# A change to a kernel

A Trainium2 kernel in Tile. Each change is traced through the code before it is run; then its result is given, and at the end why.

## The inputs

The reference program's inputs, by name, type and shape:

~~~text
x: float32 [3125, 256]
src: int32 [53125]
dst: int32 [53125]
L0_gnn_W1: float32 [256, 256]
L0_gnn_b1: float32 [256]
L0_gnn_W2: float32 [256, 256]
L0_gnn_b2: float32 [256]
L0_ffn_Wr: float32 [256, 8]
L0_ffn_br: float32 [8]
L0_ffn_ln_g: float32 [8, 256]
L0_ffn_ln_b: float32 [8, 256]
L0_ffn_W1: float32 [8, 256, 1024]
L0_ffn_b1: float32 [8, 1024]
L0_ffn_W2: float32 [8, 1024, 256]
L0_ffn_b2: float32 [8, 256]
L1_gnn_W: float32 [8, 256, 32]
L1_gnn_a: float32 [8, 160]
L1_ffn_gate_w: float32 [256, 16]
L1_ffn_gate_b: float32 [16]
L1_ffn_w1: float32 [16, 256, 512]
L1_ffn_b1: float32 [16, 512]
L1_ffn_w2: float32 [16, 512, 256]
L1_ffn_b2: float32 [16, 256]
L1_ffn_gamma: float32 [256]
L1_ffn_beta: float32 [256]
~~~

## The kernel

This version passes the check below. Parts that the changes do not touch are left out, as marked.

~~~python
from contextlib import ExitStack
import concourse.bass as bass
import concourse.tile as tile
from concourse import mybir
from concourse._compat import with_exitstack
F32 = mybir.dt.float32
BF16 = mybir.dt.bfloat16
F16 = mybir.dt.float16
I32 = mybir.dt.int32
AF = mybir.ActivationFunctionType
OP = mybir.AluOpType
AX = mybir.AxisListType
PSUM = bass.MemoryType.PSUM
DRAM = bass.MemoryType.DRAM
# ... lines 15 to 17 left out
N = 3125
D = 256
P = 125
NB = N // P
# ... lines 22 to 25 left out
HEADS = 8
HD = D // HEADS
ZW = D + 1
HW = D + HEADS
TG = T // 4
T2 = 464
NP = T2 // 2
# ... lines 33 to 35 left out
US = 256
@with_exitstack
def kernel_body(
# ... lines 39 to 56 left out
    f1_wr: bass.AP,
    f1_br: bass.AP,
    f1_w1: bass.AP,
    f1_b1: bass.AP,
    f1_w2: bass.AP,
    f1_b2: bass.AP,
# ... lines 63 to 65 left out
):
    nc = tc.nc
    V = nc.vector
    const = ctx.enter_context(tc.tile_pool(name="const", bufs=1))
    dram = ctx.enter_context(tc.tile_pool(name="dram", bufs=1, space=DRAM))
    small = ctx.enter_context(tc.tile_pool(name="small", bufs=4))
    srci = const.tile([P, EC], I32)
    nc.sync.dma_start(srci, src.rearrange("(p c) -> p c", c=EC))
    dsti = const.tile([P, EC], I32)
# ... lines 75 to 81 left out
    V.tensor_scalar(ident, diff, 0.0, None, op0=OP.is_equal)
    identb = const.tile([128, 128], BF16)
    V.tensor_scalar(identb, diff, 0.0, None, op0=OP.is_equal)
    row = const.tile([128, T2], F32)
    nc.gpsimd.iota(row, pattern=[[1, T2]], base=0, channel_multiplier=0,
                   allow_small_or_imprecise_dtypes=True)
    pcol = const.tile([128, 1], F32)
    nc.gpsimd.iota(pcol, pattern=[[0, 1]], base=0, channel_multiplier=1,
                   allow_small_or_imprecise_dtypes=True)
    minus_row = const.tile([128, 1], F32)
    V.tensor_scalar(minus_row, pcol, -1.0, -1.0, op0=OP.mult, op1=OP.add)
# ... lines 93 to 101 left out
    def layernorm(o, i, on_act=False):
        stats = small.tile([P, NB, 6], F32, name="stats", bufs=1)
        mv = small.tile([P, NB, 2], F32, name="mv", bufs=1)
        for b in range(NB):
            V.bn_stats(stats[:, b], i[:, b])
            V.bn_aggr(mv[:, b], stats[:, b])
        sd = small.tile([P, NB], F32, name="sd", bufs=1)
        nc.scalar.activation(sd, mv[:, :, 1], AF.Sqrt, bias=eps_t[:P])
        rs = small.tile([P, NB], F32, name="rs", bufs=1)
        V.reciprocal(rs, sd)
        if on_act:
            off = small.tile([P, NB], F32, name="off", bufs=1)
            V.scalar_tensor_tensor(off, mv[:, :, 0], -1.0, rs, op0=OP.mult, op1=OP.mult)
            for b in range(NB):
                nc.scalar.activation(o[:, b], i[:, b], AF.Identity, bias=off[:, b:b + 1],
                                     scale=rs[:, b:b + 1])
            return
        for b in range(NB):
            V.tensor_scalar(o[:, b], i[:, b], mv[:, b, 0:1], rs[:, b:b + 1],
                            op0=OP.subtract, op1=OP.mult)
    def transposed(psum, o, i):
# ... lines 123 to 125 left out
        nc.scalar.copy(o, pt)
    loc = const.tile([TE, T], F32)
    didx = const.tile([TE, T], I32)
    blk = const.tile([1, T], I32)
# ... lines 130 to 132 left out
    didx2 = const.tile([TE, T2], I32)
    loc2 = const.tile([TE, T2], F32)
    blk2 = const.tile([1, NP], I32)
    loc_dram = dram.tile([T2, TE], F16)
    pen_dram = dram.tile([T2, TE], BF16)
# ... lines 138 to 140 left out
    def gnn0_nodes(table):
        with tc.tile_pool(name="g0d", bufs=1) as dpool, \
                tc.tile_pool(name="g0dw", bufs=2) as work, \
                tc.tile_pool(name="g0dps", bufs=2, space=PSUM) as psum:
# ... lines 145 to 149 left out
            xn = dpool.tile([P, NB, D], F32)
            layernorm(xn, xa, on_act=True)
            nc.gpsimd.tensor_add(xa, xa, bias[:, None, :].to_broadcast([P, NB, D]))
# ... lines 153 to 155 left out
            for b in range(NB):
                xt = work.tile([128, 2, P], F32)
                transposed(psum, xt, xn[:, b])
# ... lines 159 to 161 left out
                both = own_z[b % 5]
                nc.scalar.copy(both[:, :2 * D], py)
                nc.sync.dma_start(table[b * P:(b + 1) * P, :], both[:, D:])
                nc.gpsimd.tensor_add(xa[:, b], xa[:, b], both[:, :D])
    table0 = dram.tile([N, ZW], F32)
    with tc.tile_pool(name="order", bufs=1) as pool, \
            tc.tile_pool(name="orderw", bufs=8) as work, \
            tc.tile_pool(name="order_ps", bufs=1, space=PSUM) as psum:
        iota = pool.tile([P, T], F16)
        V.tensor_copy(iota, row[:P, :T])
        srcf = pool.tile([P, EC], F32)
        V.tensor_copy(srcf, srci)
        quo_i = pool.tile([P, EC], I32)
        V.tensor_scalar(quo_i, srcf, 1.0 / P, None, op0=OP.mult)
# ... lines 176 to 178 left out
        V.scalar_tensor_tensor(rest, quo, -float(P), srcf, op0=OP.mult, op1=OP.add)
        neg = pool.tile([P, EC], F32)
        V.tensor_scalar(neg, rest, 0.0, None, op0=OP.is_lt)
        V.tensor_sub(quo, quo, neg)
        V.scalar_tensor_tensor(rest, neg, float(P), rest, op0=OP.mult, op1=OP.add)
        part_i = pool.tile([P, EC], I32)
        V.tensor_single_scalar(part_i, dsti, 9, op=OP.arith_shift_right)
        val = pool.tile([P, 2, EC], F32)
        V.tensor_scalar(rest, rest, 8.0, 8.0, op0=OP.mult, op1=OP.add)
        V.tensor_add(val[:, 0], rest, part_i)
        V.tensor_single_scalar(part_i, dsti, 511, op=OP.bitwise_and)
# ... lines 190 to 193 left out
        for k in range(NB):
            V.tensor_scalar(inb[:, k], quo, float(k), None, op0=OP.is_equal)
# ... lines 196 to 203 left out
        before = pool.tile([P, P], F32)
# ... lines 205 to 208 left out
        nc.tensor.matmul(p_before, before, per, start=True, stop=True)
# ... lines 210 to 213 left out
        tiles_i = pool.tile([128, NB], I32)
        V.tensor_copy(total, p_total)
        V.tensor_scalar(tiles_i, total, float(TE - 1), None, op0=OP.add)
        V.tensor_single_scalar(tiles_i, tiles_i, 7, op=OP.arith_shift_right)
# ... lines 218 to 220 left out
        V.tensor_tensor_scan(ends, tiles_f, tiles_f, 0.0, op0=OP.add, op1=OP.max)
        begin = pool.tile([P, NB], F32)
        V.tensor_sub(begin, ends[:P], tiles_f[:P])
        V.tensor_scalar(begin, begin, float(TE), -1.0, op0=OP.mult, op1=OP.add)
# ... lines 225 to 228 left out
        col_i = pool.tile([NB, 1], I32)
        V.tensor_scalar(col_i, p_col, float(TE - 1), None, op0=OP.add)
        V.tensor_single_scalar(col_i, col_i, 7, op=OP.arith_shift_right)
# ... lines 232 to 234 left out
        V.tensor_scalar(upto, diff[:NB, :NB], 0.0, None, op0=OP.is_ge)
# ... lines 236 to 240 left out
        V.tensor_scalar(past, row[:NB - 1, :T], ends_c[:NB - 1], None, op0=OP.is_ge)
# ... lines 242 to 251 left out
        for k in range(NB):
            V.scalar_tensor_tensor(cnt[:, k], cnt[:, k], begin[:, k:k + 1], inb[:, k],
                                   op0=OP.add, op1=OP.mult)
            nc.tensor.matmul(p_pos, ident[:P, :P], cnt[:, k], start=(k == 0), stop=(k == NB - 1))
        pos_i = pool.tile([P, EC], I32)
        V.tensor_copy(pos_i, p_pos)
        in_tile_i = pool.tile([P, EC], I32)
# ... lines 259 to 261 left out
        V.tensor_single_scalar(pos_i, pos_i, 7, op=OP.arith_shift_right)
# ... lines 263 to 266 left out
        for c in range(EC):
            here = work.tile([P, 2, TE], F16)
            V.tensor_scalar(here[:, 0], iota[:, :TE], in_tile[:, c:c + 1],
                            val[:, 0, c:c + 1], op0=OP.is_equal, op1=OP.mult)
# ... lines 271 to 275 left out
        code_i = pool.tile([TE, T], I32)
        V.tensor_copy(code_i, p_val[0])
        loc_i = pool.tile([TE, T], I32)
        V.tensor_single_scalar(loc_i, code_i, 3, op=OP.arith_shift_right)
        V.tensor_scalar(loc, loc_i, -1.0, None, op0=OP.add)
        V.tensor_single_scalar(code_i, code_i, 7, op=OP.bitwise_and)
        V.scalar_tensor_tensor(didx, code_i, 512.0, p_val[1], op0=OP.mult, op1=OP.add)
    def block_of(t):
        return nc.values_load(blk[0:1, t:t + 1], engines=[DVE], min_val=0, max_val=NB - 1,
                              skip_runtime_bounds_check_because="a sum of NB - 1 comparisons")
    def sources(pool, t0, g):
        s = pool.tile([TE, g, P], F32, name="s")
        V.tensor_tensor(s, loc[:, t0:t0 + g, None].to_broadcast([TE, g, P]),
                        row[:, None, :P].to_broadcast([TE, g, P]), op=OP.is_equal)
# ... lines 290 to 292 left out
    def gather(o, table, idx):
        nc.gpsimd.indirect_dma_start(
            out=o, out_offset=None, in_=table,
            in_offset=bass.IndirectOffsetOnAxis(ap=idx, axis=0))
    def whole(pool, o, i, shape, name):
        a = pool.tile(shape, I32, name=f"{name}a")
        V.tensor_copy(a, i)
        c = pool.tile(shape, I32, name=f"{name}c")
        V.tensor_single_scalar(c, a, TE - 1, op=OP.bitwise_and)
        V.tensor_single_scalar(a, a, 7, op=OP.arith_shift_right)
        V.tensor_copy(o[0], a)
        V.tensor_copy(o[1], c)
    def sort(pool, work, psum):
# ... lines 306 to 310 left out
        V.tensor_scalar(not_before, diff, 0.0, -1.0, op0=OP.is_le, op1=OP.mult)
        upto = pool.tile([TE, TE], F16, name="upto")
        V.tensor_scalar(upto, diff, 0.0, None, op0=OP.is_ge)
# ... lines 314 to 316 left out
        V.tensor_scalar(ident1, diff, 0.0, None, op0=OP.is_equal)
# ... lines 318 to 321 left out
        V.tensor_scalar(minus_loc, loc, -1.0, None, op0=OP.mult)
        iota = pool.tile([TE, T2], F16, name="iota16")
        V.tensor_copy(iota, row)
        target = pool.tile([TE, T], F32, name="target")
        V.tensor_scalar(target, didx, -float(N // 2), None, op0=OP.add)
        nowhere = pool.tile([TE, T], F32, name="nowhere")
        V.tensor_scalar(nowhere, loc, 0.0, float(TE * 512), op0=OP.is_lt, op1=OP.mult)
        same = [pool.tile([TG, T], F16, name=f"same{q}") for q in range(4)]
        prior = [pool.tile([TG, T], F16, name=f"prior{q}") for q in range(4)]
        for q in range(4):
            at = small.tile([TG, 1], F32, name="at", bufs=2)
            V.tensor_scalar(at, pcol[:TG], float(q * TG), None, op0=OP.add)
            V.tensor_scalar(same[q], blk_row[:TG], blk_col[:, q:q + 1], None, op0=OP.is_equal)
            V.scalar_tensor_tensor(prior[q], row[:TG, :T], at, same[q], op0=OP.is_gt, op1=OP.mult)
        def flags(t0):
            s = work.tile([TE, G, P], F16, name="s16")
            V.tensor_tensor(s, loc[:, t0:t0 + G, None].to_broadcast([TE, G, P]),
                            row[:, None, :P].to_broadcast([TE, G, P]), op=OP.is_equal)
# ... lines 340 to 350 left out
        pairs_i = pool.tile([128, NB], I32, name="pairs_i")
        V.tensor_scalar(pairs_i, total, float(2 * TE - 1), None, op0=OP.add)
        V.tensor_single_scalar(pairs_i, pairs_i, 8, op=OP.arith_shift_right)
# ... lines 354 to 356 left out
        V.tensor_tensor_scan(begin, pairs, pairs, 0.0, op0=OP.add, op1=OP.max)
        V.tensor_sub(begin, begin, pairs)
        V.tensor_scalar(begin, begin, float(2 * TE), None, op0=OP.mult)
        mine = pool.tile([TG, 4, NB], F16, name="mine")
        V.tensor_tensor(mine, blk_col[:, :, None].to_broadcast([TG, 4, NB]),
                        row[:TG, None, :NB].to_broadcast([TG, 4, NB]), op=OP.is_equal)
        at_begin = pool.tile([TG, 4, NB], F32, name="at_begin")
        V.tensor_mul(at_begin, mine, begin[:TG, None, :].to_broadcast([TG, 4, NB]))
# ... lines 365 to 367 left out
        for q in range(4):
# ... lines 369 to 374 left out
            V.tensor_scalar(deg, p_all, 1.0, None, op0=OP.mult)
# ... lines 376 to 388 left out
        def known():
# ... lines 390 to 396 left out
            own = upto_n[:, P - 1:P]
# ... lines 398 to 404 left out
            V.tensor_scalar(none, start, own, float(TE * 512), op0=OP.is_ge, op1=OP.mult)
# ... lines 406 to 421 left out
            V.tensor_scalar(tile_b, from_b, 1.0 / TE, None, op0=OP.mult)
            past = pool.tile([NB, T2], F16, name="past2")
            V.tensor_scalar(past, row[:NB], tile_b, None, op0=OP.is_ge)
# ... lines 425 to 430 left out
            V.tensor_add(end_b, from_b, own)
            is_b = pool.tile([NB, T2], F32, name="is_b")
            V.tensor_scalar(is_b, blkr[:NB], pcol[:NB], end_b, op0=OP.is_equal, op1=OP.mult)
# ... lines 434 to 441 left out
            V.tensor_tensor(valid, place, p_end, op=OP.is_lt)
# ... lines 443 to 446 left out
            V.tensor_scalar(pen, pen, 0.0, -BIG, op0=OP.is_gt, op1=OP.mult)
# ... lines 448 to 456 left out
            V.tensor_tensor_scan(in_block, before, keep, 0.0, op0=OP.add, op1=OP.mult)
# ... lines 458 to 465 left out
            V.scalar_tensor_tensor(on, before, 0.0, valid, op0=OP.is_equal, op1=OP.mult)
            V.tensor_mul(in_block, in_block, valid)
            V.scalar_tensor_tensor(loc2, on, float(P + 1), in_block, op0=OP.mult, op1=OP.max)
            V.scalar_tensor_tensor(blkr, blkr, float(P), in_block, op0=OP.mult, op1=OP.add)
# ... lines 470 to 478 left out
            for i, e in enumerate((0, TE - 1)):
                V.tensor_copy(edge_row[:, i], ident[:, e:e + 1].to_broadcast([TE, HEADS]))
# ... lines 481 to 485 left out
            for g in range(4):
                cols_g = slice(g * (T2 // 4), (g + 1) * (T2 // 4))
                for a, o, dt in ((in_block, loc_dram, F16), (pen, pen_dram, BF16)):
                    p_t = psum.tile([T2 // 4, TE], F32, name="p_misc")
                    nc.tensor.transpose(p_t, a[:, cols_g], ident)
                    rows = work.tile([T2 // 4, TE], dt, name=f"rows_{o.name}")
                    nc.scalar.copy(rows, p_t)
                    nc.sync.dma_start(o[cols_g], rows)
                yield
        def placed(t0, n):
            p_place = psum.tile([TE, n, 2], F32, name="p_place")
            for t1 in range(t0, t0 + n, G):
                s = work.tile([TE, G, P], F16, name="s_act")
                for j in range(G):
                    nc.scalar.activation(s[:, j], row[:, :P], AF.Abs,
                                         bias=minus_loc[:, t1 + j:t1 + j + 1])
                nc.scalar.activation(s, s, AF.Relu, scale=-1.0, bias=one)
                for h in range(0, G, 4):
# ... lines 504 to 507 left out
                    nc.scalar.copy(st, p_st)
                    p_like = psum.tile([TE, 4, TE], F32, name="p_like")
                    nc.tensor.matmul(p_like, ident1,
                                     not_before[:, None, :].to_broadcast([TE, 4, TE]),
# ... lines 512 to 516 left out
                    nc.scalar.activation(like, p_like, AF.Relu)
# ... lines 518 to 525 left out
            V.tensor_scalar(pos, p_place[:, :, 0], float(TE), None, op0=OP.mult)
# ... lines 527 to 533 left out
        def put(t0, n, parts):
            for t1 in range(t0, t0 + n, G):
                i = t1 - t0
                here = work.tile([TE, G, TE], F16, name="here2")
                V.tensor_tensor(here, parts[:, 1, i:i + G, None].to_broadcast([TE, G, TE]),
                                row[:, None, :TE].to_broadcast([TE, G, TE]), op=OP.is_equal)
                for j in range(G):
                    t = t1 + j
                    there = work.tile([TE, T2], F16, name="there2", bufs=6)
                    V.tensor_scalar(there, iota, parts[:, 0, i + j:i + j + 1],
                                    target[:, t:t + 1], op0=OP.is_equal, op1=OP.mult)
# ... lines 545 to 548 left out
        before = iter(())
        for t0 in range(0, T, B):
# ... lines 551 to 555 left out
            before = put(t0, B, parts)
        for _ in before:
            yield
        V.tensor_scalar(didx2, p_target, float(N // 2), None, op0=OP.add)
    def gnn0():
        with tc.tile_pool(name="g0", bufs=1) as pool, tc.tile_pool(name="g0w", bufs=3) as work, \
                tc.tile_pool(name="so", bufs=1) as so_pool, tc.tile_pool(name="sow", bufs=3) as so_work:
            acc = pool.tile([P, NB * ZW], F32)
            V.memset(acc, 0.0)
            G = 8
            with tc.tile_pool(name="g0ps", bufs=3, space=PSUM) as psum, \
                    tc.tile_pool(name="sops", bufs=1, space=PSUM) as so_psum:
# ... lines 568 to 570 left out
                for t0 in range(0, T, G):
                    s = sources(work, t0, G)
                    for j in range(G):
                        t = t0 + j
                        gz = work.tile([TE, ZW], F32, bufs=2 * G)
                        gather(gz, table0, didx[:, t:t + 1])
                        part = psum.tile([P, ZW], F32)
                        nc.tensor.matmul(part, s[:, j], gz, start=True, stop=True)
                        to_acc = acc[:, bass.ds(block_of(t) * ZW, ZW)]
# ... lines 580 to 586 left out
            accv = acc.rearrange("p (b f) -> p b f", f=ZW)
# ... lines 588 to 590 left out
            for b in range(NB):
                V.scalar_tensor_tensor(xa[:, b], accv[:, b, :D], rc[:, b:b + 1], xa[:, b],
                                       op0=OP.mult, op1=OP.add)
    def gnn1():
        table = dram.tile([N, HW], F32, name="table1")
        apart = dram.tile([NP, HW], F32, name="apart")
        tops = dram.tile([2, HEADS, NP], F32, name="tops")
        with tc.tile_pool(name="g1", bufs=1) as pool:
            acc = pool.tile([P, NB * HW], F32)
            nc.gpsimd.memset(acc, 0.0)
# ... lines 601 to 608 left out
            with tc.tile_pool(name="g1d", bufs=1) as dpool, \
                    tc.tile_pool(name="g1dw", bufs=3) as work, \
                    tc.tile_pool(name="g1dps", bufs=2, space=PSUM) as psum:
# ... lines 612 to 614 left out
                V.tensor_scalar(head, pcol, 32.0, None, op0=OP.is_ge)
                for edge in (64.0, 96.0):
                    V.scalar_tensor_tensor(head, pcol, edge, head, op0=OP.is_ge, op1=OP.add)
                V.tensor_scalar(a_col[:, 1], a_col[:, 1], -0.5, None, op0=OP.mult)
                for k in range(2):
                    for i in range(TC // 2):
                        V.tensor_scalar(to_head[:, i, k, 32 * i:32 * i + HEADS], row[:, :HEADS],
# ... lines 622 to 629 left out
                V.tensor_scalar(half5, a[:, 4 * D:], 0.5, None, op0=OP.mult)
# ... lines 631 to 636 left out
                xn = dpool.tile([P, NB, D], F32)
                layernorm(xn, xa)
                tail = dpool.tile([P, NB, 2 * HEADS], F32)
                for b in range(NB):
                    xt = work.tile([128, 2, P], F32)
                    transposed(psum, xt, xn[:, b])
# ... lines 643 to 645 left out
                    nc.scalar.copy(hp[:, b, :D], ph[:, :D])
# ... lines 647 to 655 left out
                for lo, hi in ((0, 112), (112, P)):
                    nc.sync.dma_start(tview[lo:hi, :, :D], hp[lo:hi, :, :D])
                    nc.sync.dma_start(tview[lo:hi, :, D:], tail[lo:hi, :, HEADS:])
            with tc.tile_pool(name="g1g", bufs=3) as gpool, \
                    tc.tile_pool(name="g1w", bufs=2) as work, \
                    tc.tile_pool(name="g1u", bufs=6) as upool, \
                    tc.tile_pool(name="g1pg", bufs=1, space=PSUM) as ps_g, \
                    tc.tile_pool(name="g1pt", bufs=2, space=PSUM) as ps_t, \
                    tc.tile_pool(name="g1ps", bufs=1, space=PSUM) as ps_s, \
                    tc.tile_pool(name="g1pp", bufs=2, space=PSUM) as ps_p:
                def block(i, engine):
                    return nc.values_load(blk2[0:1, i:i + 1], engines=[engine], min_val=0,
                                          max_val=NB - 1,
                                          skip_runtime_bounds_check_because="a sum of flags")
                PC = TC // 2
                def scores(c):
                    t0 = c * TC
                    gd = gpool.tile([TE, TC, HW], F32, name="gd")
                    for j in range(TC):
                        gather(gd[:, j], table, didx2[:, t0 + j:t0 + j + 1])
# ... lines 676 to 685 left out
                    nc.scalar.activation(st, st, AF.Relu, scale=-1.0, bias=one[:P])
# ... lines 687 to 689 left out
                    for i in range(PC):
# ... lines 691 to 714 left out
                        uses.append(f)
# ... lines 716 to 733 left out
                    nc.scalar.copy(top_of[0][:, c:c + 1], mx[:, 0:1])
                    nc.scalar.copy(top_of[1][:, c:c + 1], mx[:, n - 1:n])
                    return gd, al
                def sums(c, gd, al):
# ... lines 738 to 742 left out
                    V.tensor_tensor(s, loc2[:, t0:t0 + TC, None].to_broadcast([TE, TC, P + 1]),
                                    row[:, None, 1:P + 2].to_broadcast([TE, TC, P + 1]),
                                    op=OP.is_equal)
                    v = work.tile([TE, TC, HW], F32, name="v")
                    nc.scalar.copy(
                        v[:, :, D:].rearrange("e (i j) h -> e i j h", j=2),
                        p_ex.rearrange("e j (i r) -> e i j r", r=32)[:, :, :, :HEADS])
                    for i in range(PC):
                        V.tensor_mul(
                            v[:, 2 * i:2 * i + 2, :D].rearrange("e t (h d) -> e t h d", d=HD),
                            gd[:, 2 * i:2 * i + 2, :D].rearrange("e t (h d) -> e t h d", d=HD),
                            v[:, 2 * i:2 * i + 2, D:, None].to_broadcast([TE, 2, HEADS, HD]))
# ... lines 755 to 759 left out
                        to_acc = acc[:, bass.ds(block(pair, DVE) * HW, HW)]
                        V.tensor_add(to_acc, to_acc, part[:P])
                        on = upool.tile([128, HW], F32, name="on", bufs=3)
                        nc.scalar.copy(on[96:P + 1], part[96:])
# ... lines 764 to 766 left out
                for c in range(T2 // TC):
                    this = scores(c)
                    if last is not None:
                        sums(c - 1, *last)
                    last = this
                sums(T2 // TC - 1, *last)
            with tc.tile_pool(name="g1j", bufs=1) as jpool, \
                    tc.tile_pool(name="g1jw", bufs=3) as work, \
                    tc.tile_pool(name="g1jp", bufs=2, space=PSUM) as psum:
                for i in range(2):
                    for r in range(4):
                        nc.sync.dma_start(tops[i].rearrange("h (c r) -> h c r", r=4)[:, :, r],
                                          top_of[i][32 * r:32 * r + HEADS])
                own = jpool.tile([HEADS, 2, NP], F32)
                nc.sync.dma_start(own, tops.rearrange("i h n -> h i n"))
                fix = jpool.tile([128, 2, HW], F32)
                nc.gpsimd.memset(fix, 0.0)
                nc.sync.dma_start(fix[:, 0], apart[:128])
                nc.sync.dma_start(fix[:NP - 128, 1], apart[128:])
                off = jpool.tile([HEADS, NP], F32)
                V.tensor_scalar(off, alone_row, -1.0, BIG, op0=OP.add, op1=OP.mult)
                f = jpool.tile([HEADS, NP], F32)
                V.tensor_tensor_scan(f, off, own[:, 1], -BIG, op0=OP.add, op1=OP.max)
                m = jpool.tile([HEADS, NP], F32)
                V.memset(m[:, 0:1], -BIG)
                V.tensor_tensor(m[:, 1:], own[:, 0, 1:], f[:, :NP - 1], op=OP.max)
                more = jpool.tile([HEADS, NP], F32)
                V.memset(more[:, NP - 1:], -BIG)
                V.tensor_mul(more[:, :NP - 1], alone_row[:, :NP - 1], on_row[:, 1:])
                V.tensor_scalar(more[:, :NP - 1], more[:, :NP - 1], -1.0, BIG, op0=OP.add,
                                op1=OP.mult)
                V.tensor_tensor_scan(backwards(m, 0, NP - 1), backwards(more, 0, NP - 1),
                                     backwards(m, 0, NP - 1), -BIG, op0=OP.add, op1=OP.max)
                both = jpool.tile([HEADS, 2, NP], F32)
                V.tensor_sub(both[:, 0], own[:, 0], m)
                V.memset(both[:, 1, 0:1], 0.0)
                V.tensor_sub(both[:, 1, 1:], f[:, :NP - 1], m[:, 1:])
                V.tensor_scalar_min(both, both, 0.0)
                nc.scalar.activation(both, both, AF.Exp)
                V.tensor_mul(both[:, 0], both[:, 0], on_row)
                head_of = jpool.tile([HEADS, NP], F32)
                V.memset(head_of[:, 0:1], 0.0)
                V.tensor_mul(head_of[:, 1:], alone_row[:, :NP - 1], on_row[:, 1:])
                V.tensor_sub(head_of[:, 1:], on_row[:, 1:], head_of[:, 1:])
                V.tensor_scalar(both[:, 1], both[:, 1], -1.0, None, op0=OP.add)
                V.tensor_mul(both[:, 1], both[:, 1], head_of)
                scale = jpool.tile([128, 2, 2, HEADS], F32)
                V.memset(scale, 0.0)
                rhs = jpool.tile([128, 2, HW + HEADS], F32)
                hot = jpool.tile([128, 2, N], F32)
                number = jpool.tile([128, N], F32)
                nc.gpsimd.iota(number, pattern=[[1, N]], base=1, channel_multiplier=0,
                               allow_small_or_imprecise_dtypes=True)
                for g in range(2):
                    n = min(128, NP - g * 128)
                    for i in range(2):
                        ps = psum.tile([128, HEADS], F32, name="ps")
                        nc.tensor.transpose(ps[:n], both[:, i, g * 128:g * 128 + n],
                                            ident[:HEADS, :HEADS])
                        V.tensor_copy(scale[:n, g, i], ps[:n])
                    V.tensor_mul(rhs[:, g, :D].rearrange("q (h d) -> q h d", d=HD),
                                 fix[:, g, :D].rearrange("q (h d) -> q h d", d=HD),
                                 scale[:, g, 0, :, None].to_broadcast([128, HEADS, HD]))
                    V.tensor_mul(rhs[:, g, D:HW], fix[:, g, D:], scale[:, g, 0])
                    V.tensor_copy(rhs[:, g, HW:], scale[:, g, 1])
                    V.tensor_scalar(hot[:, g], number, goes_on[:, g:g + 1], None, op0=OP.is_equal)
                accv = acc.rearrange("p (b f) -> p b f", f=HW)
                xav = xa.rearrange("p b (h d) -> p b h d", d=HD)
                for b in range(NB):
                    pf = psum.tile([P, HW + HEADS], F32, name="pf")
                    for g in range(2):
                        nc.tensor.matmul(pf, hot[:, g, b * P:(b + 1) * P], rhs[:, g],
                                         start=(g == 0), stop=(g == 1))
                    keep = work.tile([P, HEADS], F32, name="keep")
                    V.tensor_scalar(keep, pf[:, HW:], 1.0, None, op0=OP.add)
                    num = work.tile([P, HW], F32, name="num")
                    V.tensor_mul(num[:, :D].rearrange("p (h d) -> p h d", d=HD),
                                 accv[:, b, :D].rearrange("p (h d) -> p h d", d=HD),
                                 keep[:, :, None].to_broadcast([P, HEADS, HD]))
                    V.tensor_mul(num[:, D:], accv[:, b, D:], keep)
                    V.tensor_add(num, num, pf[:, :HW])
                    V.tensor_scalar_add(keep, num[:, D:], 1e-16)
                    V.reciprocal(keep, keep)
                    V.tensor_mul(num[:, :D].rearrange("p (h d) -> p h d", d=HD),
                                 num[:, :D].rearrange("p (h d) -> p h d", d=HD),
# ... lines 852 to 858 stand in the diff
    V.memset(onesb, 1.0)
    def top2(pool, logits, n):
        shape = [P, NB, n]
        iota = row[:P, None, :n].to_broadcast(shape)
        gate = pool.tile(shape, F32, name="gate")
        hot = [pool.tile(shape, F32, name=f"hot{i}") for i in range(2)]
        best = [pool.tile([P, NB], F32, name=f"best{i}") for i in range(2)]
        cand = pool.tile(shape, F32, name="cand")
        first = pool.tile([P, NB], F32, name="first")
        rest = pool.tile(shape, F32, name="rest")
        cur = logits
        for i in range(2):
            V.tensor_reduce(best[i], cur, AX.X, OP.max)
            V.tensor_tensor(cand, cur, best[i][:, :, None].to_broadcast(shape), op=OP.not_equal)
            V.scalar_tensor_tensor(cand, cand, 1000.0, iota, op0=OP.mult, op1=OP.add)
            V.tensor_reduce(first, cand, AX.X, OP.min)
            V.tensor_tensor(hot[i], iota, first[:, :, None].to_broadcast(shape), op=OP.is_equal)
            if i == 0:
                V.scalar_tensor_tensor(rest, hot[0], -BIG, logits, op0=OP.mult, op1=OP.add)
                cur = rest
        e2 = pool.tile([P, NB], F32, name="e2")
        V.tensor_sub(e2, best[1], best[0])
        nc.scalar.activation(e2, e2, AF.Exp)
        w1 = pool.tile([P, NB], F32, name="w1")
        V.tensor_scalar_add(w1, e2, 1.0)
        V.reciprocal(w1, w1)
        V.tensor_mul(e2, e2, w1)
        V.tensor_mul(gate, hot[0], w1[:, :, None].to_broadcast(shape))
        V.tensor_mul(rest, hot[1], e2[:, :, None].to_broadcast(shape))
        V.tensor_add(gate, gate, rest)
        return gate, hot
    def places(pool, psum, hot, n, units):
        both = pool.tile([P, n, NB], BF16, name="both")
        V.tensor_add(both, hot[0].rearrange("p b e -> p e b"), hot[1].rearrange("p b e -> p e b"))
        flat = both.rearrange("p e b -> p (e b)")
        p_pre = psum.tile([P, n * NB], F32, name="p_pre")
        nc.tensor.matmul(p_pre, beforeb, flat, start=True, stop=True)
        p_tot = psum.tile([128, n * NB], F32, name="p_tot")
        nc.tensor.matmul(p_tot, onesb, flat, start=True, stop=True)
        tot = pool.tile([128, n * NB], F32, name="tot")
        V.tensor_copy(tot, p_tot)
        run = pool.tile([128, n * NB], F32, name="run")
        V.tensor_tensor_scan(run, tot, tot, 0.0, op0=OP.add, op1=OP.max)
        last = run.rearrange("p (e b) -> p e b", b=NB)[:, :, NB - 1]
        prior = pool.tile([128, n], F32, name="prior")
        V.memset(prior[:, 0:1], 0.0)
        V.tensor_copy(prior[:, 1:], last[:, :n - 1])
        cnt = pool.tile([128, n], F32, name="cnt")
        V.tensor_sub(cnt, last, prior)
        need_i = pool.tile([128, n], I32, name="need_i")
        V.tensor_scalar(need_i, cnt, float(US - 1), None, op0=OP.add)
        V.tensor_single_scalar(need_i, need_i, US.bit_length() - 1, op=OP.arith_shift_right)
        need = pool.tile([128, n], F32, name="need")
        V.tensor_copy(need, need_i)
        ends = pool.tile([128, n], F32, name="uends")
        V.tensor_tensor_scan(ends, need, need, 0.0, op0=OP.add, op1=OP.max)
        begin = pool.tile([128, n], F32, name="ubegin")
        V.tensor_sub(begin, ends, need)
        V.scalar_tensor_tensor(begin, begin, float(US), prior, op0=OP.mult, op1=OP.subtract)
        V.tensor_sub(run, run, tot)
        place = pool.tile([P, n, NB], F32, name="place")
        pflat = place.rearrange("p e b -> p (e b)")
        V.tensor_add(pflat, run[:P], p_pre)
        V.tensor_add(place, place, begin[:P, :, None].to_broadcast([P, n, NB]))
        uexp = pool.tile([128, units], F32, name="uexp")
        V.memset(uexp, 0.0)
        for k in range(n - 1):
            V.scalar_tensor_tensor(uexp, row[:, :units], ends[:, k:k + 1], uexp,
                                   op0=OP.is_ge, op1=OP.add)
        uexp_i = pool.tile([1, units], I32, name="uexp_i")
        V.tensor_copy(uexp_i, uexp[0:1])
        flags = pool.tile([128, units, n], F32, name="flags")
        V.tensor_tensor(flags, uexp[:, :, None].to_broadcast([128, units, n]),
                        row[:, None, :n].to_broadcast([128, units, n]), op=OP.is_equal)
        tiles = units * (US // 128)
        p_ids = psum.tile([128, 2, tiles], F32, name="p_ids")
        for i in range(2):
            at = pool.tile([P, NB, n], F32, name="at")
            V.tensor_mul(at, hot[i], place.rearrange("p e b -> p b e"))
            pos = pool.tile([P, NB], F32, name="pos")
            V.tensor_reduce(pos, at, AX.X, OP.add)
            hi_i = pool.tile([P, NB], I32, name="hi_i")
            lo_i = pool.tile([P, NB], I32, name="lo_i")
            V.tensor_copy(hi_i, pos)
            V.tensor_single_scalar(lo_i, hi_i, 127, op=OP.bitwise_and)
            V.tensor_single_scalar(hi_i, hi_i, 7, op=OP.arith_shift_right)
            lo = pool.tile([P, NB], F32, name="lo")
            hi = pool.tile([P, NB], F32, name="hi")
            V.tensor_copy(lo, lo_i)
            V.tensor_copy(hi, hi_i)
            slot = pool.tile([P, NB, 128], BF16, name="slot")
            V.tensor_tensor(slot, row[:P, None, :128].to_broadcast([P, NB, 128]),
                            lo[:, :, None].to_broadcast([P, NB, 128]), op=OP.is_equal)
            val = pool.tile([P, 2, NB, tiles], BF16, name="val")
            V.tensor_tensor(val[:, 0], row[:P, None, :tiles].to_broadcast([P, NB, tiles]),
# ... lines 954 to 992 stand in the diff
                b2t = rpool.tile([n, D], F32)
# ... lines 994 to 1008 stand in the diff
                uexp_i = pool.tile(list(uexp_i0.shape), I32, name="uexp_i")
                V.tensor_copy(uexp_i, uexp_i0)
                oh = pool.tile(list(flags.shape), F32, name="oh")
                V.tensor_copy(oh, flags)
                b1u = pool.tile([128, units, nf], F32)
                pick = rpool.tile([128, units, n], F32, name="pick")
                for f in range(nf):
                    V.tensor_mul(pick, oh, b1t[:, None, :, f].to_broadcast([128, units, n]))
                    V.tensor_reduce(b1u[:, :, f], pick, AX.X, OP.add)
                if lng is not None:
                    lnu = pool.tile([128, 2, 2, units], F32)
                    for i in range(2):
                        for k in range(2):
                            V.tensor_mul(pick, oh,
                                         lnt[:, i, None, :, k].to_broadcast([128, units, n]))
                            V.tensor_reduce(lnu[:, i, k], pick, AX.X, OP.add)
# ... lines 1025 to 1041 stand in the diff
                                       skip_runtime_bounds_check_because="a sum of n - 1 flags")
                    w1t = work.tile([128, 2, hidden], F32)
                    nc.sync.dma_start(w1t, w1[bass.ds(e, 1)].rearrange(
                        "o (k p) f -> p (o k) f", p=128))
                    w2t = work.tile([128, nf, D], F32)
                    nc.sync.dma_start(w2t, w2[bass.ds(e, 1)].rearrange(
# ... lines 1048 to 1054 stand in the diff
                            nc.tensor.transpose(pt[:, k, i * 128:(i + 1) * 128],
                                                xg[:, i, k * 128:(k + 1) * 128], ident)
                    xe = xwork.tile([128, 2, US], F32)
                    if lng is not None:
                        for k in range(2):
                            V.tensor_scalar(xe[:, k], pt[:, k], lnu[:, 0, k, u:u + 1],
                                            lnu[:, 1, k, u:u + 1], op0=OP.mult, op1=OP.add)
                    else:
                        V.tensor_copy(xe, pt)
                    gall = xwork.tile([128, NT, n], F32)
                    V.tensor_mul(gall, xg[:, :, D:],
                                 oh[:, u, None, :].to_broadcast([128, NT, n]))
                    gu = xwork.tile([128, NT], F32)
                    V.tensor_reduce(gu, gall, AX.X, OP.add)
                    ht = work.tile([128, nf, US], F32)
                    for f in range(nf):
                        ph = psum3.tile([128, US], F32)
                        for k in range(2):
                            nc.tensor.matmul(ph, w1t[:, k, f * 128:(f + 1) * 128], xe[:, k],
                                             start=(k == 0), stop=(k == 1))
                        nc.scalar.activation(ht[:, f], ph, act, bias=b1u[:, u, f:f + 1])
                    for i in range(NT):
                        py = psum3.tile([128, D], F32)
                        for f in range(nf):
                            nc.tensor.matmul(py, ht[:, f, i * 128:(i + 1) * 128], w2t[:, f],
                                             start=(f == 0), stop=(f == nf - 1))
# ... lines 1081 to 1106 stand in the diff
            V.tensor_mul(xl, xl, gam[:, None, :].to_broadcast([P, NB, D]))
            V.tensor_add(xa, xa, bet[:, None, :].to_broadcast([P, NB, D]))
            V.tensor_add(xa, xa, xl)
    gnn0()
    ffn0()
    gnn1()
    ffn1()
    nc.sync.dma_start(out.rearrange("(b p) d -> p b d", p=P), xa)
def _laid_out(inputs):
    import numpy as np
    a = {name: np.asarray(v) for name, v in inputs.items()}
    flat = {
        "x": a["x"],
        "src": a["src"],
        "dst": a["dst"],
        "g0_w": np.concatenate([a["L0_gnn_W1"].T, a["L0_gnn_W2"].T], axis=1),
        "g0_b1": a["L0_gnn_b1"],
        "g0_b2": a["L0_gnn_b2"],
        "f0_wr": a["L0_ffn_Wr"],
        "f0_br": a["L0_ffn_br"],
        "f0_g": a["L0_ffn_ln_g"].reshape(8, 2, 128).transpose(2, 0, 1),
        "f0_b": a["L0_ffn_ln_b"].reshape(8, 2, 128).transpose(2, 0, 1),
        "f0_w1": a["L0_ffn_W1"],
        "f0_b1": a["L0_ffn_b1"].reshape(8, 8, 128).transpose(2, 0, 1),
        "f0_w2": a["L0_ffn_W2"],
        "f0_b2": a["L0_ffn_b2"],
        "g1_w": a["L1_gnn_W"].transpose(1, 0, 2).reshape(D, D),
        "g1_a": a["L1_gnn_a"].reshape(HEADS, 5, HD).transpose(1, 0, 2).reshape(5 * D),
        "f1_wr": a["L1_ffn_gate_w"],
        "f1_br": a["L1_ffn_gate_b"],
        "f1_w1": a["L1_ffn_w1"],
        "f1_b1": a["L1_ffn_b1"].reshape(16, 4, 128).transpose(2, 0, 1),
        "f1_w2": a["L1_ffn_w2"],
        "f1_b2": a["L1_ffn_b2"],
        "f1_gamma": a["L1_ffn_gamma"],
        "f1_beta": a["L1_ffn_beta"],
    }
    return {name: np.ascontiguousarray(v) for name, v in flat.items()}
def kernel(**inputs):
    import concourse.bacc as bacc
    from concourse.bass_utils import run_bass_kernel_spmd
    nc = bacc.Bacc("TRN2", target_bir_lowering=False, num_devices=1)
    arrays, args = {}, []
    for name, v in _laid_out(inputs).items():
        arrays[f"in_{name}"] = v
        args.append(nc.dram_tensor(f"in_{name}", v.shape, mybir.dt.from_np(v.dtype),
                                   kind="ExternalInput").ap())
    args.append(nc.dram_tensor("out_0", (N, D), F32, kind="ExternalOutput").ap())
    with tile.TileContext(nc) as tc:
        kernel_body(tc, *args)
    r = run_bass_kernel_spmd(nc, [arrays], core_ids=[0])
    return r.results[0]["out_0"]
~~~

## The check

Each version is built for the chip and then run in the instruction-level simulator with its race detector on. The run must end, and the outputs must be finite and agree with the reference within bounds. A version can fail by a data race, a semaphore race, a deadlock, NaN or inf, wrong values, a read of memory that it has not written, or a refusal by the build. The simulator fills memory that was never written with NaN and refuses most reads of bytes that still belong to an earlier tile. Tile gives a tile its slot at its first write; tiles of one tag take their slots in the order in which the code first writes them, while other ready work may be reordered; a deadlock over slots is found when the kernel is built.

## Change 1, to the kernel above

~~~diff
--- before.py
+++ after.py
@@ -852,7 +852,7 @@
                                  keep[:, :, None].to_broadcast([P, HEADS, HD]))
                     nc.gpsimd.tensor_add(xa[:, b], xa[:, b], num[:, :D])
     spare = const.tile([128, 1], F32)
-    V.tensor_scalar(spare, pcol, float(N + P), None, op0=OP.add)
+    V.tensor_scalar(spare, pcol, float(N + 1), None, op0=OP.add)
     beforeb = const.tile([P, P], BF16)
     V.tensor_scalar(beforeb, diff[:P, :P], 0.0, None, op0=OP.is_gt)
     onesb = const.tile([P, 128], BF16)
@@ -954,39 +954,55 @@
                             hi[:, :, None].to_broadcast([P, NB, tiles]), op=OP.is_equal)
             V.tensor_scalar(val[:, 1], val[:, 0], pcol[:P], None, op0=OP.mult)
             V.tensor_mul(val[:, 0], val[:, 0],
-                         row[:P, 1:NB + 1, None].to_broadcast([P, NB, tiles]))
+                         row[:P, 1 + 32 * i:NB + 1 + 32 * i, None].to_broadcast([P, NB, tiles]))
             for b in range(NB):
                 nc.tensor.matmul(p_ids, slot[:, b], val[:, :, b],
                                  start=(i == 0 and b == 0), stop=(i == 1 and b == NB - 1))
         ids = pool.tile([128, 2, tiles], F32, name="ids")
         V.tensor_copy(ids, p_ids)
+        second = pool.tile([128, tiles], F32, name="second")
+        V.tensor_scalar(second, ids[:, 0], 31.5, None, op0=OP.is_ge)
+        V.scalar_tensor_tensor(ids[:, 0], second, -32.0, ids[:, 0], op0=OP.mult, op1=OP.add)
         unused = pool.tile([128, tiles], F32, name="unused")
-        V.tensor_scalar(unused, ids[:, 0], 0.5, spare, op0=OP.is_lt, op1=OP.mult)
-        V.scalar_tensor_tensor(ids[:, 0], ids[:, 0], float(P), ids[:, 1],
+        V.tensor_scalar(unused, ids[:, 0], 0.5, None, op0=OP.is_lt)
+        V.scalar_tensor_tensor(ids[:, 0], ids[:, 1], float(NB), ids[:, 0],
                                op0=OP.mult, op1=OP.add)
-        idx = pool.tile([128, tiles], I32, name="idx")
-        V.scalar_tensor_tensor(idx, ids[:, 0], -float(P), unused, op0=OP.add, op1=OP.add)
+        V.scalar_tensor_tensor(ids[:, 0], unused, spare, ids[:, 0], op0=OP.mult, op1=OP.add)
+        idx = pool.tile([128, 2, tiles], I32, name="idx")
+        V.tensor_scalar(idx[:, 0], ids[:, 0], -1.0, None, op0=OP.add)
+        own = pool.tile([128, tiles], F32, name="own")
+        V.tensor_scalar(own, row[:, :tiles], 128.0, float(N), op0=OP.mult, op1=OP.add)
+        V.tensor_mul(own, own, unused)
+        V.scalar_tensor_tensor(own, second, float(N), own, op0=OP.mult, op1=OP.add)
+        V.scalar_tensor_tensor(idx[:, 1], ids[:, 0], -1.0, own, op0=OP.add, op1=OP.add)
         return idx, uexp_i, flags
     def moe(acc, xin, xexp, n, hidden, wr, br, w1, b1, w2, b2, act, lng=None, lnb=None):
         nf = hidden // 128
         units = (2 * N + n * (US - 1)) // US
+        NT = US // 128
         xtab = dram.tile([N + 128, D + n], F32, name=f"xtab{n}")
-        sums = dram.tile([N + 128, D], F32, name=f"sums{n}")
-        with tc.tile_pool(name="moe", bufs=1) as pool:
+        sums = dram.tile([2 * N + units * US, D], F32, name=f"sums{n}")
+        xtab_v = xtab[:N].rearrange("(p b) f -> p b f", b=NB)
+        halves = ((0, 112), (112, P))
+        with tc.tile_pool(name="moe", bufs=1) as pool, \
+                tc.tile_pool(name="moew", bufs=2) as work, \
+                tc.tile_pool(name="moex", bufs=3) as xwork:
             b1t = pool.tile([128, n, nf], F32)
             nc.sync.dma_start(b1t, b1)
             if lng is not None:
                 lnt = pool.tile([128, 2, n, 2], F32)
                 nc.sync.dma_start(lnt[:, 0], lng)
                 nc.sync.dma_start(lnt[:, 1], lnb)
+            zero = pool.tile([128, D + n], F32)
+            nc.gpsimd.memset(zero, 0.0)
+            nc.sync.dma_start(xtab[N:], zero)
+            for b in range(0, NB, 5):
+                for lo, hi in halves:
+                    nc.sync.dma_start(xtab_v[lo:hi, b:b + 5, :D], xexp[lo:hi, b:b + 5])
             with tc.tile_pool(name="moer", bufs=1) as rpool, \
-                    tc.tile_pool(name="moerw", bufs=2) as work, \
+                    tc.tile_pool(name="moerw", bufs=2) as rwork, \
                     tc.tile_pool(name="moerp", bufs=2, space=PSUM) as psum, \
                     tc.tile_pool(name="moerp1", bufs=1, space=PSUM) as psum1:
-                zero = rpool.tile([128, D + n], F32)
-                nc.gpsimd.memset(zero, 0.0)
-                nc.sync.dma_start(xtab[N:], zero)
-                nc.sync.dma_start(sums[N:], zero[:, :D])
                 wrt = rpool.tile([128, 2, n], F32)
                 nc.sync.dma_start(wrt, wr.rearrange("(k p) e -> p k e", p=128))
                 brt = spread(rpool, "brt", br, n)
@@ -994,15 +1010,15 @@
                 nc.sync.dma_start(b2t, b2)
                 logits = rpool.tile([P, NB, n], F32)
                 for b in range(NB):
-                    xr = work.tile([128, 2, P], F32)
+                    xr = rwork.tile([128, 2, P], F32)
                     transposed(psum, xr, xin[:, b])
                     pl = psum.tile([P, n], F32, name="pl")
                     for k in range(2):
                         nc.tensor.matmul(pl, xr[:, k], wrt[:, k], start=(k == 0), stop=(k == 1))
                     V.tensor_add(logits[:, b], pl, brt)
                 gate, hot = top2(rpool, logits, n)
-                V.tensor_copy(xexp[:, :, D:], gate)
-                nc.sync.dma_start(xtab[:N].rearrange("(b p) f -> p b f", p=P), xexp)
+                for lo, hi in halves:
+                    nc.sync.dma_start(xtab_v[lo:hi, :, D:], gate[lo:hi])
                 idx0, uexp_i0, flags = places(rpool, psum1, hot, n, units)
                 idx = pool.tile(list(idx0.shape), I32, name="idx")
                 V.tensor_copy(idx, idx0)
@@ -1025,17 +1041,16 @@
                 for b in range(NB):
                     pg = psum.tile([n, P], F32, name="pl")
                     nc.tensor.transpose(pg, gate[:, b], ident[:P, :P])
-                    gt = work.tile([n, P], F32)
+                    gt = rwork.tile([n, P], F32)
                     nc.scalar.copy(gt, pg)
                     pb = psum.tile([P, D], F32, name="pt")
                     nc.tensor.matmul(pb, gt, b2t, start=True, stop=True)
-                    V.tensor_add(acc[:, b], acc[:, b], pb)
-                nc.sync.dma_start(sums[:N].rearrange("(b p) f -> p b f", p=P), acc)
-            NT = US // 128
-            with tc.tile_pool(name="moew", bufs=2) as work, \
-                    tc.tile_pool(name="moex", bufs=3) as xwork, \
-                    tc.tile_pool(name="moeps", bufs=2, space=PSUM) as psum, \
+                    gb = rwork.tile([P, D], F32)
+                    nc.scalar.copy(gb, pb)
+                    nc.gpsimd.tensor_add(acc[:, b], acc[:, b], gb)
+            with tc.tile_pool(name="moeps", bufs=2, space=PSUM) as psum, \
                     tc.tile_pool(name="moeps3", bufs=3, space=PSUM) as psum3:
+                puts = []
                 for u in range(units):
                     e = nc.values_load(uexp_i[0:1, u:u + 1], engines=[SP], min_val=0,
                                        max_val=n - 1,
@@ -1048,7 +1063,7 @@
                         "o (f p) d -> p (o f) d", p=128))
                     xg = xwork.tile([128, NT, D + n], F32)
                     for i in range(NT):
-                        gather(xg[:, i], xtab, idx[:, u * NT + i:u * NT + i + 1])
+                        gather(xg[:, i], xtab, idx[:, 0, u * NT + i:u * NT + i + 1])
                     pt = psum.tile([128, 2, US], F32)
                     for i in range(NT):
                         for k in range(2):
@@ -1081,26 +1096,39 @@
                         yv = xwork.tile([128, D], F32)
                         V.tensor_scalar(yv, py, gu[:, i:i + 1], None, op0=OP.mult)
                         t = u * NT + i
-                        nc.gpsimd.indirect_dma_start(
+                        put = nc.gpsimd.indirect_dma_start(
                             out=sums, out_offset=bass.IndirectOffsetOnAxis(
-                                ap=idx[:, t:t + 1], axis=0),
-                            in_=yv, in_offset=None, compute_op=OP.add)
-        nc.sync.dma_start(acc, sums[:N].rearrange("(b p) f -> p b f", p=P))
+                                ap=idx[:, 1, t:t + 1], axis=0),
+                            in_=yv, in_offset=None).ins
+                        tc.declare_no_dep(put, group=f"puts{n}", reason="rows of their own")
+                        tc.add_to_no_dep_group(f"puts{n}", put)
+                        puts.append(put)
+            both = [sums[i * N:(i + 1) * N].rearrange("(p b) d -> p b d", b=NB) for i in range(2)]
+            with tc.tile_pool(name="moey", bufs=2) as ypool:
+                for b in range(0, NB, 5):
+                    y = ypool.tile([P, 2, 5, D], F32)
+                    for i in range(2):
+                        for lo, hi in halves:
+                            got = nc.sync.dma_start(y[lo:hi, i], both[i][lo:hi, b:b + 5]).ins
+                            for put in puts:
+                                tc.add_manual_dep(got, put.name, mybir.DependencyInfo(
+                                    mybir.DependencyClass.Sync, mybir.DependencyReason.DATA),
+                                    reason="every put's rows")
+                    V.tensor_add(acc[:, b:b + 5], acc[:, b:b + 5], y[:, 0])
+                    V.tensor_add(acc[:, b:b + 5], acc[:, b:b + 5], y[:, 1])
     def ffn0():
         with tc.tile_pool(name="f0", bufs=1) as pool:
             xl = pool.tile([P, NB, D], F32)
             layernorm(xl, xa)
-            xn = pool.tile([P, NB, D + 8], F32)
-            layernorm(xn[:, :, :D], xl)
+            xn = pool.tile([P, NB, D], F32)
+            layernorm(xn, xl)
             moe(xa, xl, xn, 8, 1024, f0_wr, f0_br, f0_w1, f0_b1, f0_w2, f0_b2, AF.Gelu,
                 f0_g, f0_b)
     def ffn1():
         with tc.tile_pool(name="f1", bufs=1) as pool:
             xl = pool.tile([P, NB, D], F32)
             layernorm(xl, xa)
-            xe = pool.tile([P, NB, D + 16], F32)
-            nc.scalar.copy(xe[:, :, :D], xl)
-            moe(xl, xl, xe, 16, 512, f1_wr, f1_br, f1_w1, f1_b1, f1_w2, f1_b2, AF.Relu)
+            moe(xl, xl, xl, 16, 512, f1_wr, f1_br, f1_w1, f1_b1, f1_w2, f1_b2, AF.Relu)
             gam = spread(pool, "gam", f1_gamma, D)
             bet = spread(pool, "bet", f1_beta, D)
             layernorm(xl, xl)
~~~

### Trace

1. The diff, hunk by hunk.
 - `spare` becomes `pcol + N + 1`.
 - `places`: the `i = 1` values of `val[:, 0]` are shifted by 32. New tiles `second` and `own`. `idx` becomes [128, 2, tiles]. Row number is now `p * NB + b`.
 - `moe`: `sums` grows to `2 * N + units * US` rows. `xtab_v` is a "(p b)" view. Pools `moew` and `moex` open early, and `zero` moves to `pool`. `xexp` goes to `xtab` before routing.
 - Router: `work` becomes `rwork`, and gate columns go to `xtab` straight from `gate`.
 - Bias: `pb` passes through the new tile `gb`, then a GpSimd add into `acc`. The initial store to `sums` is gone.
 - Units: the gather uses `idx[:, 0]`. The scatter is a plain write through `idx[:, 1]`, in a no-dep group.
 - Tail: pool `moey`, tile `y`, manual dependencies, two adds into `acc`.
 - `ffn0` and `ffn1`: narrower `xn`, and `xl` passed as `xexp`.

2. Index encoding. For i=0, `row[:P, 1:26]` gives b+1 = 1..25. For i=1, `row[:P, 33:58]` gives 33..57, inside the T2 = 464 columns. `val` is BF16 and these integers are exact, as is `pcol` up to 124. `val[:, 1]` is formed from `val[:, 0]` before the `tensor_mul`, so it holds p alone. Can an i=0 value look like an i=1 value? At most 25 against the test 31.5, so no. After `second * -32 + ids`, the value is again b+1.

3. Gather index. Used slot: `ids[:, 1] * NB + ids[:, 0]` = 25p + b + 1, then -1 gives 25p + b. First token 0; middle p=62, b=12: 1562; last p=124, b=24: 3124. `xtab[:N].rearrange("(p b) f -> p b f", b=NB)` puts `xexp[p, b]` at exactly that row. Unused slot: ids are 0 and 0, `unused` = 1, so 1 * (p + 3126) - 1 = 3125 + p, up to 3252. `xtab` has 3253 rows, and `xtab[N:]` is written from `zero`, which is memset over all 264 or 272 columns.

4. Scatter index. `own` starts as 128t + 3125 and is multiplied by `unused`; `second * N` is then added.
 - First choice: 25p + b, in 0..3124.
 - Second choice: 3125..6249.
 - Unused: 3125 + p + 128t + 3125 = 6250 + 128t + p.
 For n=8, units = (6250 + 2040)//256 = 32, tiles = 64, and the last row is 6250 + 8191 = 14441 in a `sums` of 6250 + 8192 = 14442 rows. For n=16, units = 10330//256 = 40, tiles = 80, last row 16489 of 16490. The integers are exact in fp32, being below 2^24. In bounds.

5. Are rows unique, and is every row read later written? `top2` picks one index per choice through `first`, and masks it by `-BIG` for the second, so each token has one first and one second slot. `place` gives each (expert, token) pair its own slot. Units suffice, since each expert rounds up by at most 255. Therefore rows 0..6249 are each written once, and unused slots have separate rows that are never read. A repeated destination within one scatter, which the Trainium skill's DMA page warns about, does not arise.

6. Accumulation in `p_ids`: `start` is only at i=0, b=0 and `stop` at the last, 2 * 80 * 4 = 640 bytes, one bank. Loop shape unchanged.

7. Operand rules. `second`, `own` and `unused` are SBUF fp32 at partition 0 with 128 partitions. `spare` is a [128, 1] scalar in SBUF. `gb` is needed because GpSimd cannot read PSUM: `nc.scalar.copy(gb, pb)` reads PSUM on ScalarE, and `nc.gpsimd.tensor_add(acc[:, b], acc[:, b], gb)` has only SBUF operands. Legal.

8. Writers of `xtab`. `xexp[lo:hi, b:b + 5]` for b = 0, 5, 10, 15, 20 and both halves covers 125 partitions and columns :D. `gate[lo:hi]` covers D:. Shapes [112, 5, 256] and [13, 5, 256] match on both sides. The split 112/13 steps partitions in dim 0 only on the SBUF side. Gathers name all of `xtab`, so Tile orders them behind every such store and the zero store.

9. `ffn1` passes `xl` as `acc`, `xin` and `xexp`. Does the bias add spoil the source? The stores and transposes read `xl` earlier in the code; the write `acc[:, b]` comes later and has a tracked write-after-read on the same tile. The table thus keeps the unmodified rows, as needed. In `ffn0`, `acc` is `xa` and the table source is `xn`.

10. Gate columns for unused slots are zero, so `gu` is 0 and the write is finite. Result per token: old `acc` + gate-weighted bias + row r + row N+r. The earlier version started `sums` from `acc` and added both; same value up to rounding order.

11. PSUM. Router: `pt` and `pl` at two buffers, plus three single tags, 7 banks. Units: `pt` two, `ph` and `py` three each, 8 banks, opened after the router pools close. `gb` adds none.

12. SBUF, `ffn0`, where the early pools now overlap the router.
 - `moew`: (8192 + 8192 + 8192) * 2 = 49152.
 - `moex`: (2112 + 2048 + 64 + 32 + 1024) * 3 = about 15.8 KB.
 - `xl`, `xn`, `xa`: 3 * 25600 = 76800.
 - `rpool`: `slot` 6400, `val` 6400, the rest about 15 KB, near 28 KB.
 - `rwork`: (1000 + 500 + 1024) * 2, near 5 KB. `pool`: near 5 KB.
 Sum near 180 KB against about 212,800 usable, leaving about 33 KB for `const` and `small`. Printed constants such as `row`, `loc2`, `didx2` are about 1.9 KB each. Unseen constants (for instance where `own_z` lives) stop an exact total; no overflow is shown. `ffn1` is lighter: `moew` halves and `xe` is gone.

13. Scatters without mutual order. Does dropping the order race? Two puts touch disjoint rows (step 5). Plain writes replace accumulation, so the skill's warning about read-modify-write beside another access no longer applies. The group holds only puts, so the edge from `V.tensor_scalar(yv, ...)` to a put, and the reuse of a `yv` slot after its put, involve an instruction outside the group. Whether the race detector takes real rows for an indirect destination is not visible; the separate rows per unused tile would serve such a detector.

14. Tail reads. `got` reads `sums`, written by up to 80 puts that finish in any order. The Trainium skill's DMA page states that no queue orders two DMAs. `for put in puts: tc.add_manual_dep(got, put.name, ... DependencyClass.Sync ...)` attaches all of them to each of the 20 reads. `got` is the dependent and `put` the earlier instruction; a reversed edge would form a cycle with the automatic edge, and the printed lines do not establish the builder's argument meaning beyond that call. `y` is filled for both i and all 125 partitions before the adds, and two buffers rotate over five trips with their readers already in the code.

15. Slot deadlock. `w1t` loads need `e` from `uexp_i`, which is written in the router; holding `moew` earlier gives the router no new wait, since it uses `rwork`. No cycle appears.

16. Weighing. Index arithmetic, coverage, bounds and operand rules close. The remaining risks, in order: the detector or builder handling of the no-dep group (race), then an SBUF total with unseen constants. The riskiest new access is the read of `sums` by `got`, closed by the `add_manual_dep` loop over every put. The forecast is a pass.

Verdict before the run: it passes the check (chance of passing: 80 in 100).

### Result

The version passed the check. It also gave the right result on a Trainium2 chip.

## Why change 1 passed

A near version produced NaN or inf:

~~~text
NonfiniteError: sums8_13986 has 256 nan elements, 0.17857142857142858%
~~~

From that version to this one:

~~~diff
--- before.py
+++ after.py
@@ -972,8 +972,8 @@
         V.tensor_scalar(idx[:, 0], ids[:, 0], -1.0, None, op0=OP.add)
         own = pool.tile([128, tiles], F32, name="own")
-        V.tensor_scalar(own, row[:, :tiles], 128.0, float(N - 1), op0=OP.mult, op1=OP.add)
+        V.tensor_scalar(own, row[:, :tiles], 128.0, float(N), op0=OP.mult, op1=OP.add)
         V.tensor_mul(own, own, unused)
         V.scalar_tensor_tensor(own, second, float(N), own, op0=OP.mult, op1=OP.add)
-        V.tensor_tensor(idx[:, 1], ids[:, 0], own, op=OP.add)
+        V.scalar_tensor_tensor(idx[:, 1], ids[:, 0], -1.0, own, op0=OP.add, op1=OP.add)
         return idx, uexp_i, flags
     def moe(acc, xin, xexp, n, hidden, wr, br, w1, b1, w2, b2, act, lng=None, lnb=None):
~~~

The change drops the initial store of `acc` into `sums` and the accumulating scatter, so every row that the tail reads must be written by exactly one plain put. The easiest break is the index arithmetic. After `ids[:, 1] * NB + ids[:, 0]`, a used slot holds 25p + b + 1. In `V.scalar_tensor_tensor(idx[:, 1], ids[:, 0], -1.0, own, ...)` the -1.0 gives first choices rows 0 to 3124 and, with `second * N`, second choices rows 3125 to 6249. Those are the rows that `both` reads.

The near version added `ids[:, 0]` and `own` without the -1. It compensated only the unused slots, through `float(N - 1)`. Its used slots wrote rows 1 to 6250, so nothing wrote row 0. The message reports 256 NaN elements, one row of D. The percentage matches a read of 112 * 5 * 256 = 143360 elements, the shape of `both[0][0:112, 0:5]`, the only read of that shape that holds row 0. That the simulator fills unwritten memory with NaN comes from the check's rules. The coverage rule comes from the code.

By reading, the `add_manual_dep` loop asks for completion order by tying each `got` to every put; no run shown here leaves the loop out, so its need is inferred. The Trainium skill's DMA page says that a queue does not order dependent DMAs.

The trace in hindsight. The forecast was right. Steps 4 and 5 decided it: the indices come out as 0..3124, 3125..6249 and 6250 + 128t + p, and each row read later is written once. The near version breaks exactly that coverage. The pass settles the SBUF total left open in step 12, which rested on constants in left-out lines. It also settles for this build the handling of the no-dep group in step 13 and the argument order of `add_manual_dep` in step 14, neither of which the printed code could show. The run on the chip gave the right result too; one run does not prove an order on every schedule.

To carry over. When scatters stop accumulating onto an initialised DRAM table and become plain writes to rows of their own, compute the index for the first, last and unused slots, and compare the set of rows written with the set read back.
